# A change to a kernel

A Trainium2 kernel in Tile. Each change is traced through the code before it is run; then its result is given, and at the end why.

## The inputs

From the reference program:

~~~python
kernel_name = 'mk_decoder_preln_d1_seqx_r4_c10cc1'
~~~

The reference program's inputs, by name, type and shape:

~~~text
x: float32 [2, 512, 1024]
pos_BxS: int32 [2, 512]
ctx_1024: float32 [2, 1024, 256]
L0_attn_q_weight: float32 [1024, 1024]
L0_attn_q_scale: float32 [1024]
L0_attn_k_weight: float32 [256, 1024]
L0_attn_k_scale: float32 [256]
L0_attn_v_weight: float32 [256, 1024]
L0_attn_v_scale: float32 [256]
L0_attn_o_weight: float32 [1024, 1024]
L0_attn_o_scale: float32 [1024]
L0_xattn_attn_read_w: float32 [256, 3, 4]
L0_xattn_attn_read_g: float32 [768]
L0_xattn_attn_read_b: float32 [768]
L0_xattn_qkv_w: float32 [3, 256, 256]
L0_xattn_attn_wod_w: float32 [264, 256]
L0_xattn_attn_wab_w: float32 [112, 256]
L0_xattn_attn_wab_b: float32 [112]
L0_xattn_attn_du_w: float32 [256, 8]
L0_xattn_attn_du_b: float32 [256]
L0_xattn_mlp_read_w: float32 [256, 2, 4]
L0_xattn_mlp_read_g: float32 [512]
L0_xattn_mlp_read_b: float32 [512]
L0_xattn_mlp_wod_w: float32 [264, 1024]
L0_xattn_mlp_wab_w: float32 [112, 1024]
L0_xattn_mlp_wab_b: float32 [112]
L0_xattn_mlp_du_w: float32 [256, 8]
L0_xattn_mlp_du_b: float32 [256]
L0_ffn_gate: float32 [8, 16]
L0_ffn_kernel: float32 [1024, 1024]
L0_ffn_bias: float32 [1024]
L0_ffn_lora_A: float32 [16, 32, 1024]
L0_ffn_lora_B: float32 [16, 1024, 32]
L0_ffn_lora_A_shared: float32 [32, 1024]
L0_ffn_lora_B_shared: float32 [1024, 32]
~~~

## The kernel

This version passes the check below. Parts that the changes do not touch are left out, as marked.

~~~python
import math
from contextlib import ExitStack
import numpy as np
import concourse.bass as bass
import concourse.tile as tile
from concourse import mybir
from concourse.masks import make_identity
from concourse._compat import with_exitstack
F32 = mybir.dt.float32
BF16 = mybir.dt.bfloat16
I32 = mybir.dt.int32
AF = mybir.ActivationFunctionType
ALU = mybir.AluOpType
AX = mybir.AxisListType
P = 128
NB = 2
S = 512
NT = S // P
D = 1024
ND = D // P
H = 256
NOUT = H + 112 + 8
EPS = 1e-5
TWO_PI = 2.0 * math.pi
def _head_bits(v, bits):
    m, e = math.frexp(v)
# ... lines 27 to 51 stand in the diff
        e = ctx.enter_context
        self.cp = e(tc.tile_pool(name="const", bufs=1))
        self.sb = e(tc.tile_pool(name="sb", bufs=1))
        self.ps = e(tc.tile_pool(name="ps", bufs=1, space=bass.MemoryType.PSUM))
        dram = e(tc.tile_pool(name="dram", bufs=1, space=bass.MemoryType.DRAM))
        self.kept = [[dram.tile([P, D], F32, name=f"kept{b}{q}") for q in range(NT)] for b in range(NB)]
        self.turn = 0
        self.n = 0
    def _name(self, what):
# ... lines 61 to 71 stand in the diff
        return self.sb.tile(shape, F32, tag=tag, name=self._name(tag), bufs=bufs)
    def const(self, shape, what, dtype=F32, tag=None):
        return self.cp.tile(shape, dtype, tag=tag or what, name=what)
    def bank(self, shape, dtype=F32):
# ... lines 76 to 97 stand in the diff
        self.tc.keep_in_program_order(self.nc.sync.dma_start(out=dst, in_=src))
    def exp_and_log(self):
        self.tc.keep_in_program_order(
            self.nc.scalar.preload_act_table_set("natural_log_exp_and_others")
        )
    def constants(self):
        nc = self.nc
        self.ident = self.const([P, P], "ident")
        make_identity(nc, self.ident)
        self.ident16 = self.const([P, P], "ident16", BF16)
        nc.vector.tensor_copy(self.ident16, self.ident)
        self.ones = self.const([P, P], "ones")
        nc.gpsimd.memset(self.ones, 1.0)
        self.ones16 = self.const([P, P], "ones16", BF16)
# ... lines 112 to 121 left out
        self.parts = [self.const([P, NT, 4, 32], f"parts{i}", BF16) for i in range(2)]
# ... lines 123 to 128 left out
        nc.vector.tensor_reduce(
            self.eye, self.ident.rearrange("p (j r) -> p r j", j=4), AX.X, ALU.add
        )
    def nan_to_num(self, dst, y):
        nc = self.nc
        m = self.row(list(y.shape), I32)
        nc.gpsimd.tensor_scalar(m, y, 0.0, 0.0, ALU.mult, ALU.is_equal)
        nc.gpsimd.tensor_scalar(dst, y, 1e6, -1e6, ALU.min, ALU.max)
        nc.vector.scalar_tensor_tensor(dst, y, 0.0, dst, ALU.max, ALU.min)
        nc.vector.copy_predicated(dst, m, y)
    def statistics(self, parts, n=1):
        nc = self.nc
        mv = self.small([P, n, 2], f"mv{n}")
        for o in range(n):
# ... lines 143 to 163 stand in the diff
            self.evacuate(dst[:, 4 * g : 4 * g + 4, :], self.transposes(src, g))
    def addends(self, d, src):
        nc = self.nc
        rest = self.row(list(src.shape))
        nc.scalar.copy(d[0], src)
        nc.vector.tensor_tensor(rest, src, d[0], ALU.subtract)
        nc.scalar.copy(d[1], rest)
        nc.gpsimd.tensor_tensor(d[2], rest, d[1], ALU.subtract)
# ... lines 172 to 178 stand in the diff
    def maxima(self, q, k, causal, done, before):
        nc = self.nc
        mx = self.small([P, NT, 4], "mx")
        for qt in range(NT):
            nk = (qt + 1) * P if causal else S
            s = self.scores(
                lambda j: q(j, qt * P, (qt + 1) * P), lambda j: k(j, 0, nk), slice(0, nk), not causal
            )
# ... lines 187 to 193 stand in the diff
            yield nk / 512 * 1.1 + 0.1
            t = next(before, None)
            if t is not None:
                yield t
        parts = self.parts[self.flip]
        self.flip = 1 - self.flip
        rest = self.small([P, NT, 4], "rest")
        nc.vector.tensor_scalar(parts[:, :, :, 0], mx, -1.0, None, ALU.mult)
        nc.vector.scalar_tensor_tensor(rest, mx, -1.0, parts[:, :, :, 0], ALU.mult, ALU.subtract)
        nc.vector.tensor_copy(parts[:, :, :, 1], rest)
        nc.vector.tensor_tensor(parts[:, :, :, 2], rest, parts[:, :, :, 1], ALU.subtract)
# ... lines 205 to 211 stand in the diff
            yield 0.4
        return turned()
    def attend(self, dst, q, k, v, shift, scale, causal, before):
        nc = self.nc
        out = self.bank([P, S])
        def probabilities(kt):
            q0 = kt * P if causal else 0
            s = self.scores(
                lambda j: k(j, kt * P, (kt + 1) * P), lambda j: q(j, q0, S), slice(q0, S), False
# ... lines 221 to 233 stand in the diff
            for pr in range(2):
                nc.scalar.activation(p[:, 2 * pr : 2 * pr + 2, q0:], s[pr][:, :, q0:], AF.Exp, scale=scale)
            return p
        width = [1 - kt / NT if causal else 1 for kt in range(NT)]
        p = probabilities(0)
        yield 1.6
        for kt in range(NT):
            if kt + 1 < NT:
                later = probabilities(kt + 1)
# ... lines 243 to 258 stand in the diff
        nc.scalar.copy(av, out)
        return self.finish(dst, av, None if causal else held)
    def finish(self, dst, av, added):
        nc = self.nc
        yield 0.0
        if added is None:
            sums, at = av, 16
# ... lines 266 to 272 stand in the diff
            nc.scalar.copy(sums, t)
# ... lines 274 to 280 stand in the diff
        )
        wide = self.row([P, NT, 4, 32])
        nc.vector.tensor_copy(wide, inv.unsqueeze(3).to_broadcast([P, NT, 4, 32]))
# ... lines 284 to 290 stand in the diff
        yield 0.5
    def binary_weights(self, w, dst, chunk, first):
        nc = self.nc
# ... lines 294 to 332 stand in the diff
        kv = self.slab([P, 2, 2, S])
        v = kv[:, 1].rearrange("p a (c d) -> p (a c) d", d=H)
        self.qkv[b] = (qs, kv, v)
        def features(dst, cols, col):
            t = self.bank([P, S])
            yield from self.accumulating(
                t, [(cols(i), xt[n][:, i, :]) for i in range(ND) for n in range(3)], 0.217
            )
            y = self.row([P, S])
            nc.scalar.activation(y, t, AF.Copy, scale=self.cs[:, col : col + 1])
            self.nan_to_num(dst, y)
        wq, wkv = w
        for c in range(2):
            yield from features(kv[:, 0, c, :], lambda i: wkv[:, i, c * P : (c + 1) * P], 8 + c)
        for q0 in range(0, NT, 2):
            t = self.bank([P, 2, H])
            for q in (q0, q0 + 1):
                yield from self.accumulating(
                    t[:, q - q0, :],
                    [(xt[n][:, i, q * P : (q + 1) * P], wkv[:, i, H:]) for i in range(ND) for n in range(3)],
                    0.11,
                )
            y = self.row([P, 2 * H])
            nc.vector.tensor_tensor(
                y.rearrange("p (a b) -> p a b", a=2), t,
                self.cv.unsqueeze(1).to_broadcast([P, 2, H]), ALU.mult,
            )
            self.nan_to_num(v[:, q0 : q0 + 2, :].rearrange("p a b -> p (a b)"), y)
        for c in range(8):
            yield from features(
                qs[c // 4][:, c % 4, :], lambda i: wq[c // 4][:, i, (c % 4) * P : (c % 4 + 1) * P], c
            )
# ... lines 365 to 375 left out
    def maxima_1(self, b):
        self.shifts[b] = []
        later = self.group(b, 0)
        left = iter(())
        for g in range(8):
            q, k, _ = later
            if g < 7:
                later = self.group(b, g + 1)
            left = yield from self.maxima(q, k, False, self.shifts[b], left)
        yield from left
    def attention_1(self, b):
        nc = self.nc
        at = [self.slab([P, ND, S], BF16) for _ in range(3)]
        self.at[b] = at
        later = self.group(b, 0)
        left = iter(())
        for g in range(8):
            def normalised(av, inv, g=g):
                nc.vector.tensor_tensor(av, av, inv, ALU.mult)
                self.addends([d[:, g, :] for d in at], av)
            q, k, v = later
            if g < 7:
                later = self.group(b, g + 1)
            left = yield from self.attend(
                normalised, q, k, v, self.shifts[b][g], 1.0 / math.sqrt(32.0), False, left
            )
# ... lines 402 to 420 stand in the diff
                yield from self.accumulating(
                    t,
                    [(at[n][:, i, q * P : (q + 1) * P], self.wo[h][:, i, :]) for i in range(ND) for n in range(3)],
                    0.217,
                )
                y = self.row([P, 512])
# ... lines 427 to 435 stand in the diff
        nc, a = self.nc, self.a
        T = NB * NT
        pos = self.const([P, T], "pos", I32)
        self.load(pos, a["pos"])
        work = self.page([P, D])
        used = 0
        def taken(*shape):
            nonlocal used
            n = math.prod(shape)
            used += n
            t = work[:, used - n : used]
            return t if len(shape) == 1 else t.rearrange("p (a b) -> p a b", b=shape[1])
# ... lines 448 to 458 left out
        N = T * 8
# ... lines 460 to 465 left out
        parts = taken(3, N)
        n = taken(3, N)
        high, low = n[:, 0, :], n[:, 1, :]
# ... lines 469 to 501 left out
    def rotation_table(self, b):
        nc = self.nc
        toks = slice(b * NT, (b + 1) * NT)
        sin, cos, neg = (self.sincos[:, i, :].rearrange("p (t f) -> p t f", f=8)[:, toks, :] for i in range(3))
        table = self.slab([P, 3, S])
        for kind, rows in enumerate(((cos, cos, neg, sin), (cos, cos, cos, cos), (neg, sin, neg, sin))):
            pat = self.row([P, NT, 4, 4, 8])
            for i, what in enumerate(rows):
                nc.gpsimd.tensor_copy(pat[:, :, :, i, :], what.unsqueeze(2).to_broadcast([P, NT, 4, 8]))
            pat = pat.rearrange("p t s i f -> p (t s i f)")
            self.evacuate(table[:, kind, :].rearrange("p (t n) -> p t n", n=P), self.transposes(pat, 0))
            yield 0.5
        self.table[b] = table
# ... lines 515 to 542 stand in the diff
                o = dst(c)[:, q * P : (q + 1) * P]
                if self.turn % 2:
                    nc.vector.tensor_scalar(
                        o, t[:, i, :], gb[:, 0, c : c + 1], gb[:, 1, c : c + 1], ALU.mult, ALU.add
                    )
                else:
                    nc.scalar.activation(
                        o, t[:, i, :], AF.Identity, scale=gb[:, 0, c : c + 1], bias=gb[:, 1, c : c + 1]
                    )
            yield 0.12 * m
    def state_weights(self):
        a = self.a
        self.wr1 = self.const([P, 8, 96], "read1", tag="read")
        self.load(self.wr1, a["read1"])
        self.gb1 = self.const([P, 2, 6], "gain1")
        self.load(self.gb1, a["gain1"])
    def state_inputs(self, b):
# ... lines 560 to 573 stand in the diff
        v = self.slab([P, NT, 512])
        for kind, (y, dst) in enumerate(((ys[0], qq), (ys[1], kk), (ys[1], None))):
            w = self.page([P, 2, 512])
            self.load(w, self.a["proj"][:, kind])
            for g in range(4):
                t = self.bank([P, S])
                self.accumulate(t, [(w[:, i, g * P : (g + 1) * P], y[:, i, :]) for i in range(2)])
                to = self.row([P, S]) if dst is None else dst[:, g, :]
                nc.vector.tensor_tensor(to, t, table[:, kind, :], ALU.mult)
                if dst is None:
                    nc.gpsimd.tensor_tensor(kk[:, g, :], kk[:, g, :], to, ALU.add)
                yield 1.7
        w = self.page([P, 2, 512])
# ... lines 587 to 601 left out
    def maxima_2(self, b):
        self.shifts[b] = []
        left = iter(())
        for g in range(4):
            q, k, _ = self.state[b][g]
            left = yield from self.maxima(q, k, True, self.shifts[b], left)
        yield from left
    def attention_2(self, b):
        at = self.slab([P, 4, S])
        self.at[b] = at
        left = iter(())
        for g in range(4):
            q, k, v = self.state[b][g]
            left = yield from self.attend(
                lambda av, inv, g=g: self.nc.vector.tensor_tensor(at[:, g, :], av, inv, ALU.mult),
                q, k, v, self.shifts[b][g], 0.25, True, left,
            )
        yield from left
    def write_weights(self, n, nk):
        a = self.a
        w = [self.slab([P, 4, NOUT]) for _ in range(nk // 4)]
        for i, t in enumerate(w):
            self.load(t, a[f"write{n}"][:, 4 * i : 4 * i + 4])
        if n not in self.small_weights:
            bias = self.const([P, 112], f"bias{n}")
            self.load(bias, a[f"bias{n}"].partition_broadcast(P))
            du = self.const([9, H], f"du{n}")
            self.load(du, a[f"du{n}"])
            self.small_weights[n] = bias, du
        return w, *self.small_weights[n]
    def write_all(self, b, y, nk, weights):
        nc = self.nc
        w, bias, du = weights
        t = self.bank([8, S])
        yield from self.accumulating(t, [(w[i // 4][:, i % 4, H + 112 :], y(i)) for i in range(nk)], 0.856, 2)
        low = self.row([9, S])
        nc.gpsimd.memset(low, 1.0)
        nc.vector.tensor_copy(low[0:8, :], t)
        for q in range(NT):
            toks = slice(q * P, (q + 1) * P)
            t = self.bank([P, 512])
            yield from self.accumulating(
# ... lines 644 to 650 stand in the diff
            nc.scalar.copy(z[:, :H], td)
            nc.vector.tensor_tensor(z[:, H:], t[:, H : H + 48], bias[:, :48], ALU.add)
            nc.vector.tensor_tensor(o[:, H:], t[:, H + 48 : H + 112], bias[:, 48:], ALU.add)
            yield 0.5
            e = self.row([P, H + 48])
            u = self.row([P, H + 48])
            nc.vector.scalar_tensor_tensor(e, z, -1.0, z, ALU.mult, ALU.min)
            nc.scalar.activation(e, e, AF.Exp)
            nc.vector.tensor_scalar(u, e, 1.0, None, ALU.add)
            nc.vector.scalar_tensor_tensor(e, u, -1.0, e, ALU.add, ALU.subtract)
            nc.scalar.activation(u, u, AF.Ln)
            nc.gpsimd.tensor_tensor(u, u, e, ALU.subtract)
            nc.vector.scalar_tensor_tensor(z, z, 0.0, u, ALU.max, ALU.add)
            g = self.small([P, 48], "g")
            nc.vector.tensor_scalar(g, z[:, H:], EPS, None, ALU.add)
            nc.vector.reciprocal(g, g)
            nc.vector.tensor_tensor(g, g, o[:, H : H + 48], ALU.mult)
            self.write(self.tokens(b, q), z[:, :H], z[:, H:], o[:, :H], g, o[:, H + 48 :])
    def write(self, hs, delta, spa, out, g, bskip):
# ... lines 670 to 683 left out
        nc.vector.scalar_tensor_tensor(
# ... lines 685 to 689 left out
            ALU.mult,
        )
        nc.gpsimd.tensor_tensor(n3, n3, out.unsqueeze(2).to_broadcast([P, H, 3]), ALU.mult)
        nc.vector.tensor_tensor(m3, m3, hs[:, :, 0:3], ALU.mult)
        nc.vector.tensor_tensor(hs[:, :, 0:3], m3, n3, ALU.subtract)
        k = self.row([P, H])
        nc.gpsimd.tensor_tensor(
            k.rearrange("p (s r) -> p s r", s=16),
            delta.rearrange("p (s r) -> p s r", s=16),
            bskip.unsqueeze(1).to_broadcast([P, 16, 16]),
            ALU.mult,
        )
        nc.gpsimd.tensor_tensor(k, k, out, ALU.mult)
# ... lines 703 to 713 stand in the diff
        self.load(self.wr2, a["read2"])
        self.gb2 = self.const([P, 2, 4], "gain2")
        self.load(self.gb2, a["gain2"])
# ... lines 717 to 739 stand in the diff
        nc = self.nc
        mt = self.mt[b]
        if b == 0:
            self.w2 = self.write_weights(2, ND)
        yield from self.write_all(b, lambda i: mt[i // 4][:, i % 4, :], ND, self.w2)
        for q in range(NT):
            xs = self.tokens(b, q)
            kept = self.page([P, D])
            self.load(kept, self.kept[b][q][:, :])
            nc.gpsimd.tensor_tensor(xs, xs, kept, ALU.add)
    def factors(self):
        nc, a = self.nc, self.a
        gate = self.const([P, 4, 8], "gate")
# ... lines 753 to 779 left out
        self.be = self.slab([P, 2, D])
        for b in range(2):
            for h in range(2):
# ... lines 783 to 790 left out
                self.evacuate(self.be[:, b, h * 512 : (h + 1) * 512], t)
                yield 3.4
    def dense_weights(self):
        nc, a = self.nc, self.a
        sa = self.page([P, D])
        self.load(sa, a["shared_A"])
        sbt = self.page([P, D])
        self.load(sbt, a["shared_B"])
        self.wk = []
        for h in range(2):
            for g in range(2):
# ... lines 802 to 813 stand in the diff
        self.load(self.bias, a["bias"].partition_broadcast(P))
# ... lines 815 to 832 stand in the diff
                )
        axe = self.row([P, P])
        nc.vector.tensor_copy(axe, t)
        yield 3.6
        for q in range(NT):
            toks = slice(q * P, (q + 1) * P)
            slot = slice(32 * q, 32 * q + 32)
            t = self.pair()
            for h in range(2):
                cols = slice(h * 512, (h + 1) * 512)
                yield from self.accumulating(
                    t[:, h, :],
                    [(xt[i // 4][:, i % 4, toks], self.wk[2 * h + i // 4][:, i % 4, :]) for i in range(ND)]
                    + [(axe[slot, :], self.be[slot, b, cols])],
                    0.86, 3,
                )
            y = self.page([P, D])
            nc.vector.tensor_tensor(
                y.rearrange("p (h n) -> p h n", h=2), t, self.tokens(b, q).rearrange("p (h n) -> p h n", h=2), ALU.add
            )
            self.load(self.out[b * S + q * P : b * S + (q + 1) * P, :], y)
    def build(self):
        a = self.a
# ... lines 856 to 901 stand in the diff
@with_exitstack
def kernel_body(ctx: ExitStack, tc: tile.TileContext, a, out):
    Kernel(ctx, tc, a, out).build()
def _columns(v):
    return v.reshape(-1, P).T
def _rows(w):
    return w.reshape(-1, P, w.shape[1]).transpose(1, 0, 2)
def _read_blocks(w):
    o = w.shape[1]
    blocks = np.zeros((8, 32, 4, o, 32), w.dtype)
# ... lines 912 to 914 left out
def _slots(w, order):
    halves = w.reshape(16, 2, 8, H)
    slots = np.zeros((16, 4, 8, H), w.dtype)
# ... lines 918 to 928 left out
def _layout(inputs):
    g = {k: np.asarray(v) for k, v in inputs.items()}
    at, xa, ff = "L0_attn_", "L0_xattn_", "L0_ffn_"
# ... lines 932 to 967 left out
def kernel(**inputs):
# ... lines 969 to 971 left out
    arrays, args = {}, {}
    for name, v in _layout(inputs).items():
        arrays[f"in_{name}_dram"] = v
        args[name] = nc.dram_tensor(
# ... lines 976 to 982 left out
~~~

## The check

Each version is built for the chip and then run in the instruction-level simulator with its race detector on. The run must end, and the outputs must be finite and agree with the reference within bounds. A version can fail by a data race, a semaphore race, a deadlock, NaN or inf, wrong values, a read of memory that it has not written, or a refusal by the build. The simulator fills memory that was never written with NaN and refuses most reads of bytes that still belong to an earlier tile. Tile gives a tile its slot at its first write; tiles of one tag take their slots in the order in which the code first writes them, while other ready work may be reordered; a deadlock over slots is found when the kernel is built.

## Change 1, to the kernel above

~~~diff
--- before.py
+++ after.py
@@ -27,25 +27,46 @@
     return math.ldexp(math.trunc(m * 2.0**bits), e - bits)
 def _centred(v):
     return v - TWO_PI * round(v / TWO_PI)
-def weave(main, side, share):
+def beside(main, side, share):
     due = 0.0
     for t in main:
+        yield t
         due += t * share
         while side is not None and due > 0:
             t = next(side, None)
             if t is None:
                 side = None
             else:
+                yield t
                 due -= t
     if side is not None:
-        run(side)
-def run(*streams):
-    for stream in streams:
-        for _ in stream:
-            pass
+        yield from side
+def until(stream, spent):
+    while spent > 0:
+        t = next(stream)
+        spent -= t
+        yield t
+def weave(main, side, share):
+    run(beside(main, side, share))
+def run(stream):
+    for _ in stream:
+        pass
 def chain(*streams):
     for stream in streams:
         yield from stream
+def staggered(streams, behind=1):
+    waiting, going = list(streams), []
+    turn = 0
+    while waiting or going:
+        if waiting and turn % behind == 0:
+            going.append(waiting.pop(0))
+        turn += 1
+        for stream in list(going):
+            t = next(stream, None)
+            if t is None:
+                going.remove(stream)
+            else:
+                yield t
 class Kernel:
     def __init__(self, ctx, tc, a, out):
         self.tc, self.nc, self.a, self.out = tc, tc.nc, a, out
@@ -61,11 +82,11 @@
         self.n += 1
         return f"{what}_{self.n}"
     def slab(self, shape, dtype=F32):
-        return self.sb.tile(shape, dtype, tag="slab", name=self._name("slab"), bufs=13)
-    def probs(self, shape):
-        return self.sb.tile(shape, F32, tag="probs", name=self._name("probs"), bufs=4)
+        return self.sb.tile(shape, dtype, tag="slab", name=self._name("slab"), bufs=12)
+    def probs(self, shape, dtype=F32):
+        return self.sb.tile(shape, dtype, tag="probs", name=self._name("probs"), bufs=4)
     def page(self, shape):
-        return self.sb.tile(shape, F32, tag="page", name=self._name("page"), bufs=6)
+        return self.sb.tile(shape, F32, tag="page", name=self._name("page"), bufs=8)
     def row(self, shape, dtype=F32):
         return self.sb.tile(shape, dtype, tag="row", name=self._name("row"), bufs=10)
     def small(self, shape, tag, bufs=4):
@@ -76,22 +97,24 @@
         return self.ps.tile(shape, dtype, tag="bank", name=self._name("bank"), bufs=2)
     def pair(self):
         return self.ps.tile([P, 2, 512], F32, tag="pair", name=self._name("pair"), bufs=3)
-    def evacuate(self, dst, src):
+    def mm(self, *args, **kw):
+        self.tc.keep_in_program_order(self.nc.tensor.matmul(*args, **kw))
+    def turn_block(self, dst, src, ident):
+        self.tc.keep_in_program_order(self.nc.tensor.transpose(dst, src, ident))
+    def evacuate(self, dst, src, by=None):
         self.turn += 1
-        if self.turn % 2:
+        if by == "vector" or by is None and self.turn % 2:
             self.nc.vector.tensor_copy(dst, src)
         else:
             self.nc.scalar.copy(dst, src)
-    def accumulate(self, dst, pairs, pinned=False):
+    def accumulate(self, dst, pairs):
         last = len(pairs) - 1
         for i, (l, r) in enumerate(pairs):
-            m = self.nc.tensor.matmul(dst, lhsT=l, rhs=r, start=i == 0, stop=i == last)
-            if pinned and i == 0:
-                self.tc.keep_in_program_order(m)
+            self.mm(dst, lhsT=l, rhs=r, start=i == 0, stop=i == last)
     def accumulating(self, dst, pairs, each, step=8):
         last = len(pairs) - 1
         for i, (l, r) in enumerate(pairs):
-            self.nc.tensor.matmul(dst, lhsT=l, rhs=r, start=i == 0, stop=i == last)
+            self.mm(dst, lhsT=l, rhs=r, start=i == 0, stop=i == last)
             if (i + 1) % step == 0 or i == last:
                 yield each * (i % step + 1)
     def load(self, dst, src):
@@ -143,21 +166,20 @@
             st = self.small([P, 2, 6], "st")
             for i, piece in enumerate(parts[o]):
                 nc.vector.bn_stats(st[:, i, :], piece)
-            nc.vector.bn_aggr(mv[:, o, :], st)
+            nc.vector.bn_aggr(mv[:, o, :], st[:, : len(parts[o])])
         r = self.small([P, n], f"rstd{n}")
         nc.scalar.activation(r, mv[:, :, 1], AF.Ln, bias=self.eps)
         nc.scalar.activation(r, r, AF.Exp, scale=-0.5)
         return mv, r
     def normalised(self, x):
         mv, r = self.statistics([[x[:, :512], x[:, 512:]]])
-        xn = self.page([P, D])
-        self.nc.vector.tensor_scalar(xn, x, mv[:, 0, 0:1], r, ALU.subtract, ALU.mult)
-        return xn, mv, r
+        self.nc.vector.tensor_scalar(x, x, mv[:, 0, 0:1], r, ALU.subtract, ALU.mult)
+        return mv, r
     def transposes(self, src, g):
         t = self.bank([P, 4, P])
         for i in range(4):
             c = 4 * g + i
-            self.nc.tensor.transpose(t[:, i, :], src[:, c * P : (c + 1) * P], self.ident)
+            self.turn_block(t[:, i, :], src[:, c * P : (c + 1) * P], self.ident)
         return t
     def transposed(self, dst, src):
         for g in range(2):
@@ -172,7 +194,7 @@
     def scores(self, lhs, rhs, width, stop):
         s = [self.pair() for _ in range(2)]
         for j in (2, 0, 1, 3):
-            self.nc.tensor.matmul(
+            self.mm(
                 s[j // 2][:, j % 2, width], lhsT=lhs(j), rhs=rhs(j), start=True, stop=stop
             )
         return s
@@ -187,7 +209,7 @@
             for pr in range(2):
                 if causal:
                     for jj in range(2):
-                        nc.tensor.matmul(
+                        self.mm(
                             s[pr][:, jj, qt * P : nk], lhsT=self.ident16, rhs=self.late[0], start=False, stop=True
                         )
                 nc.vector.tensor_reduce(mx[:, qt, 2 * pr : 2 * pr + 2], s[pr][:, :, :nk], AX.X, ALU.max)
@@ -205,7 +227,7 @@
         def turned():
             t = self.bank([P, NT, P], BF16)
             for qt in range(NT):
-                nc.tensor.transpose(t[:, qt, :], parts[:, qt].rearrange("p j i -> p (j i)"), self.ident16)
+                self.turn_block(t[:, qt, :], parts[:, qt].rearrange("p j i -> p (j i)"), self.ident16)
             shift = self.sb.tile([P, S], BF16, tag="shift", name=self._name("shift"), bufs=8)
             nc.scalar.copy(shift, t.rearrange("p a b -> p (a b)"))
             done.append(shift)
@@ -221,13 +243,13 @@
             )
             for j in range(4):
                 if causal:
-                    nc.tensor.matmul(
+                    self.mm(
                         s[j // 2][:, j % 2, q0 : q0 + P], lhsT=self.ident16, rhs=self.late[1],
                         start=False, stop=False,
                     )
             for j in range(4):
                 r = slice(32 * j, 32 * j + 3)
-                nc.tensor.matmul(
+                self.mm(
                     s[j // 2][:, j % 2, q0:], lhsT=self.ones16[r, :], rhs=shift[r, q0:], start=False, stop=True
                 )
             p = self.probs([P, 4, S])
@@ -243,16 +265,16 @@
                 yield 1.6 * width[kt + 1]
             q0 = kt * P if causal else 0
             for j in range(4):
-                nc.tensor.matmul(
+                self.mm(
                     out[32 * j : 32 * j + 32, q0:], lhsT=v(kt, j), rhs=p[:, j, q0:],
                     start=kt == 0, stop=kt == NT - 1,
                 )
+            yield 1.1 * width[kt]
+            t = next(before, None)
             if not causal and kt:
                 nc.vector.tensor_tensor(p, held, p, ALU.add)
             held = p
-            yield 1.1 * width[kt]
             p = later
-            t = next(before, None)
             if t is not None:
                 yield t
         av = self.row([P, S])
@@ -266,7 +288,7 @@
         else:
             t = self.bank([P, S])
             for j in range(4):
-                nc.tensor.matmul(
+                self.mm(
                     t[32 * j : 32 * j + 32, :], lhsT=self.ones[:, :32], rhs=added[:, j, :], start=True, stop=True
                 )
             sums, at = self.row([P, S]), 0
@@ -274,7 +296,7 @@
             yield 1.1
         t = self.bank([P, S])
         for qt in range(NT):
-            nc.tensor.transpose(t[:, qt * P : (qt + 1) * P], sums[:, qt * P : (qt + 1) * P], self.ident)
+            self.turn_block(t[:, qt * P : (qt + 1) * P], sums[:, qt * P : (qt + 1) * P], self.ident)
         inv = self.small([P, NT, 4], "inv")
         nc.vector.reciprocal(
             inv, t.rearrange("p (a j i) -> p a j i", a=NT, i=32)[:, :, :, at]
@@ -284,7 +306,7 @@
         yield 0.5
         t = self.bank([P, S])
         for qt in range(NT):
-            nc.tensor.transpose(
+            self.turn_block(
                 t[:, qt * P : (qt + 1) * P], wide[:, qt].rearrange("p j i -> p (j i)"), self.ident
             )
         dst(av, t)
@@ -294,39 +316,45 @@
         col = slice(first + chunk, first + chunk + 1)
         wn = self.page([P, D])
         self.load(wn, w[chunk * P : (chunk + 1) * P, :])
-        nc.vector.tensor_reduce(self.mean[:, col], wn, AX.X, ALU.add, apply_absolute_value=True)
+        if first == 12:
+            ab = self.row([P, D], BF16)
+            nc.scalar.activation(ab, wn, AF.Abs, accum_out=self.mean[:, col])
+        else:
+            nc.vector.tensor_reduce(self.mean[:, col], wn, AX.X, ALU.add, apply_absolute_value=True)
         nc.vector.tensor_scalar(self.mean[:, col], self.mean[:, col], 1.0 / D, 1e-8, ALU.mult, ALU.max)
         inv = self.small([P, 1], "inv_mean")
         nc.vector.reciprocal(inv, self.mean[:, col])
         sg = self.row([P, D], BF16)
         nc.scalar.activation(sg, wn, AF.Sign, scale=inv)
         nc.vector.tensor_tensor(self.cs[:, col], self.mean[:, col], self.wscale[:, col], ALU.mult)
+        yield 0.3
         t = self.bank([P, ND, P], BF16)
         for i in range(ND):
-            nc.tensor.transpose(t[:, i, :], sg[:, i * P : (i + 1) * P], self.ident16)
-        self.evacuate(dst, t)
+            self.turn_block(t[:, i, :], sg[:, i * P : (i + 1) * P], self.ident16)
+        self.evacuate(dst, t, by="scalar" if first == 12 else None)
+        yield 0.6
     def scale_rows(self, dst, first, n):
-        nc = self.nc
         for g in range(0, n, 4):
             m = min(4, n - g)
             t = self.bank([P, 4, P])
             for i in range(m):
                 dg = self.row([P, P])
                 c = first + g + i
-                nc.vector.tensor_scalar(dg, self.ident, self.cs[:, c : c + 1], None, ALU.mult)
-                nc.tensor.matmul(t[:, i, :], lhsT=self.ones, rhs=dg, start=True, stop=True)
+                self.nc.vector.tensor_scalar(dg, self.ident, self.cs[:, c : c + 1], None, ALU.mult)
+                self.mm(t[:, i, :], lhsT=self.ones, rhs=dg, start=True, stop=True)
             self.evacuate(dst[:, g * P : (g + m) * P], t[:, :m, :].rearrange("p a b -> p (a b)"))
-    def split_inputs(self, b):
-        xt = [self.slab([P, ND, S], BF16) for _ in range(3)]
-        for q in range(NT):
+            yield 0.3 * m
+    def split_inputs(self, b, xt):
+        def tile_of(q):
             x = self.page([P, D])
             self.load(x, self.a["x"][b * S + q * P : b * S + (q + 1) * P, :])
-            xn, _, _ = self.normalised(x)
+            self.normalised(x)
+            yield 0.5
             for g in range(2):
-                t = self.transposes(xn, g)
+                t = self.transposes(x, g)
                 self.addends([d[:, 4 * g : 4 * g + 4, q * P : (q + 1) * P] for d in xt], t)
-            yield 1.1
-        return xt
+                yield 0.5
+        return staggered([tile_of(q) for q in range(NT)])
     def projections(self, b, xt, w):
         nc = self.nc
         qs = [self.slab([P, 4, S]) for _ in range(2)]
@@ -402,19 +430,20 @@
         yield from left
     def output_weights(self):
         self.wo = [self.slab([P, ND, 512], BF16) for _ in range(2)]
-        for c in range(8):
-            self.binary_weights(self.a["o_weight"], self.wo[c // 4][:, :, (c % 4) * P : (c % 4 + 1) * P], c, 12)
-            yield 0.8
+        yield from staggered(
+            [
+                self.binary_weights(self.a["o_weight"], self.wo[c // 4][:, :, (c % 4) * P : (c % 4 + 1) * P], c, 12)
+                for c in range(8)
+            ]
+        )
         self.co = self.const([P, D], "co")
-        self.scale_rows(self.co, 12, 8)
-        yield 2.0
+        yield from self.scale_rows(self.co, 12, 8)
     def output_1(self, b):
         nc = self.nc
         at = self.at[b]
-        self.x[b] = [self.slab([P, 2, D]) for _ in range(2)]
         for q in range(NT):
-            self.load(self.tokens(b, q), self.a["x"][b * S + q * P : b * S + (q + 1) * P, :])
-        for q in range(NT):
+            x = self.page([P, D])
+            self.load(x, self.a["x"][b * S + q * P : b * S + (q + 1) * P, :])
             for h in range(2):
                 cols = slice(h * 512, (h + 1) * 512)
                 t = self.bank([P, 512])
@@ -427,9 +456,8 @@
                 nc.vector.tensor_tensor(y, t, self.co[:, cols], ALU.mult)
                 clean = self.row([P, 512])
                 self.nan_to_num(clean, y)
-                xs = self.tokens(b, q)[:, cols]
-                nc.gpsimd.tensor_tensor(xs, xs, clean, ALU.add)
-            self.load(self.kept[b][q][:, :], self.tokens(b, q))
+                nc.gpsimd.tensor_tensor(x[:, cols], x[:, cols], clean, ALU.add)
+            self.load(self.kept[b][q][:, :], x)
     def tokens(self, b, q):
         return self.x[b][q // 2][:, q % 2, :]
     def rotations(self):
@@ -515,28 +543,35 @@
     def read(self, x, w, gb, nout, dst, q):
         nc = self.nc
         xt = self.page([P, ND, P])
-        self.transposed(xt, x)
-        yield 1.0
+        for g in range(2):
+            self.evacuate(xt[:, 4 * g : 4 * g + 4, :], self.transposes(x, g))
+            yield 0.5
         n = nout * 32
-        t = self.pair()
-        for c in range(8):
-            at = c % 4 * n
-            nc.tensor.matmul(t[:, c // 4, at : at + n], lhsT=xt[:, c, :], rhs=w[:, c, :], start=True, stop=True)
-        ts = [t[:, h, : 4 * n].rearrange("p (c o h) -> p c o h", c=4, o=nout) for h in range(2)]
-        mv, rstd = self.statistics([[t[:, :, o, :] for t in ts] for o in range(nout)], nout)
-        yield 2.2
         yn = self.page([P, nout, 2, 4, 32])
+        for h in range(2):
+            t = self.bank([P, 4, nout, 32])
+            for c in range(4):
+                self.mm(
+                    t[:, c].rearrange("p o h -> p (o h)"), lhsT=xt[:, 4 * h + c, :], rhs=w[:, 4 * h + c, :],
+                    start=True, stop=True,
+                )
+            for o in range(nout):
+                self.evacuate(yn[:, o, h], t[:, :, o, :])
+            yield n / 128 * 1.0
+        rows = [yn[:, o].rearrange("p a c h -> p (a c h)") for o in range(nout)]
+        mv, rstd = self.statistics([[r] for r in rows], nout)
         for o in range(nout):
-            for h in range(2):
-                nc.vector.tensor_scalar(
-                    yn[:, o, h], ts[h][:, :, o, :], mv[:, o, 0:1], rstd[:, o : o + 1], ALU.subtract, ALU.mult
-                )
+            nc.vector.tensor_scalar(
+                rows[o], rows[o], mv[:, o, 0:1], rstd[:, o : o + 1], ALU.subtract, ALU.mult
+            )
+        yield 0.5
+        yield 0.5
         yn = yn.rearrange("p o a c h -> p (o a c h)")
         for g in range(0, 2 * nout, 4):
             m = min(4, 2 * nout - g)
             t = self.bank([P, 4, P])
             for i in range(m):
-                nc.tensor.transpose(t[:, i, :], yn[:, (g + i) * P : (g + i + 1) * P], self.ident)
+                self.turn_block(t[:, i, :], yn[:, (g + i) * P : (g + i + 1) * P], self.ident)
             for i in range(m):
                 c = g + i
                 self.turn += 1
@@ -560,14 +595,18 @@
         nc = self.nc
         yield from self.rotation_table(b)
         ys = [self.page([P, 2, S]) for _ in range(3)]
-        self.norm[b] = []
-        for q in range(NT):
-            xn, mv, r = self.normalised(self.tokens(b, q))
+        self.norm[b] = {}
+        def tile_of(q):
+            x = self.page([P, D])
+            self.load(x, self.kept[b][q][:, :])
+            mv, r = self.normalised(x)
             keep = self.small([P, 2], "norm", bufs=8)
             nc.vector.tensor_copy(keep[:, 1:2], r)
             nc.vector.tensor_scalar(keep[:, 0:1], mv[:, 0, 0:1], r, -1.0, ALU.mult, ALU.mult)
-            self.norm[b].append(keep)
-            yield from self.read(xn, self.wr1, self.gb1, 3, lambda c: ys[c // 2][:, c % 2, :], q)
+            self.norm[b][q] = keep
+            yield 0.5
+            yield from self.read(x, self.wr1, self.gb1, 3, lambda c: ys[c // 2][:, c % 2, :], q)
+        yield from staggered([tile_of(q) for q in range(NT)], 4)
         table = self.table[b]
         qq = self.slab([P, 4, S])
         kk = self.slab([P, 4, S])
@@ -644,7 +683,7 @@
                 t[:, : H + 112], [(y(i)[:, toks], w[i // 4][:, i % 4, : H + 112]) for i in range(nk)], 0.62, 4
             )
             td = self.bank([P, H])
-            nc.tensor.matmul(td, lhsT=low[:, toks], rhs=du, start=True, stop=True)
+            self.mm(td, lhsT=low[:, toks], rhs=du, start=True, stop=True)
             z = self.row([P, H + 48])
             o = self.row([P, H + 64])
             nc.scalar.copy(o[:, :H], t[:, :H])
@@ -703,11 +742,14 @@
         nc.gpsimd.tensor_tensor(hs[:, :, 3], hs[:, :, 3], k, ALU.add)
     def write_1(self, b):
         nc = self.nc
+        self.x[b] = [self.slab([P, 2, D]) for _ in range(2)]
+        weights = self.write_weights(1, 4)
         for q in range(NT):
             keep = self.norm[b][q]
             xs = self.tokens(b, q)
+            self.load(xs, self.kept[b][q][:, :])
             nc.scalar.activation(xs, xs, AF.Identity, scale=keep[:, 1:2], bias=keep[:, 0:1])
-        yield from self.write_all(b, lambda i: self.at[b][:, i, :], 4, self.write_weights(1, 4))
+        yield from self.write_all(b, lambda i: self.at[b][:, i, :], 4, weights)
     def mlp_weights(self):
         a = self.a
         self.wr2 = self.const([P, 8, 64], "read2", tag="read")
@@ -717,23 +759,27 @@
     def mlp_inputs(self, b):
         if b == 0:
             self.mlp_weights()
-        gu = self.gu[b] = self.slab([P, 4, S])
-        for q in range(NT):
-            yield from self.read(self.tokens(b, q), self.wr2, self.gb2, 2, lambda c: gu[:, c, :], q)
+        gu = self.gu[b] = [self.page([P, 2, S]) for _ in range(2)]
+        yield from staggered(
+            [
+                self.read(self.tokens(b, q), self.wr2, self.gb2, 2, lambda c: gu[c // 2][:, c % 2, :], q)
+                for q in range(NT)
+            ],
+            4,
+        )
     def mlp(self, b):
         nc = self.nc
         gu = self.gu[b]
-        mt = self.mt[b] = [self.slab([P, 4, S]) for _ in range(2)]
+        mt = self.mt[b] = [(self.slab if b else self.probs)([P, 4, S]) for _ in range(2)]
         for c in range(ND):
             cx = self.row([P, 4, P])
             self.load(cx, self.a["ctx"][:, :, c * P : (c + 1) * P])
-            tg = self.bank([P, S])
-            self.accumulate(tg, [(cx[:, i, :], gu[:, i, :]) for i in range(2)], pinned=True)
-            tu = self.bank([P, S])
-            self.accumulate(tu, [(cx[:, 2 + i, :], gu[:, 2 + i, :]) for i in range(2)])
+            t = self.pair()
+            for h in range(2):
+                self.accumulate(t[:, h, :], [(cx[:, 2 * h + i, :], gu[h][:, i, :]) for i in range(2)])
             sg = self.row([P, S])
-            nc.scalar.activation(sg, tg, AF.Silu)
-            nc.vector.tensor_tensor(mt[c // 4][:, c % 4, :], tu, sg, ALU.mult)
+            nc.scalar.activation(sg, t[:, 0, :], AF.Silu)
+            nc.vector.tensor_tensor(mt[c // 4][:, c % 4, :], t[:, 1, :], sg, ALU.mult)
             yield 3.4
         self.exp_and_log()
     def write_2(self, b):
@@ -802,12 +848,16 @@
                 cols = slice(h * 512, (h + 1) * 512)
                 w = self.probs([P, 4, 512])
                 self.load(w, a["kernel"][g * 512 : (g + 1) * 512, cols].rearrange("(i p) o -> p i o", p=P))
+                t = [self.pair() for _ in range(2)]
                 for j in range(4):
                     r = slice(32 * j, 32 * j + 32)
                     i = 4 * g + j
-                    t = self.bank([P, 512])
-                    nc.tensor.matmul(t, lhsT=sa[r, i * P : (i + 1) * P], rhs=sbt[r, cols], start=True, stop=True)
-                    nc.vector.tensor_tensor(w[:, j, :], t, w[:, j, :], ALU.add)
+                    self.mm(
+                        t[j // 2][:, j % 2, :], lhsT=sa[r, i * P : (i + 1) * P], rhs=sbt[r, cols], start=True, stop=True
+                    )
+                for k in range(2):
+                    wp = w[:, 2 * k : 2 * k + 2, :]
+                    nc.vector.tensor_tensor(wp, t[k], wp, ALU.add)
                 self.wk.append(w)
                 yield 1.8
         self.bias = self.page([P, D])
@@ -815,18 +865,22 @@
     def dense(self, b):
         nc = self.nc
         xt = [self.slab([P, 4, S]) for _ in range(2)]
-        for q in range(NT):
+        def tile_of(q):
             xs = self.tokens(b, q)
-            xn, _, _ = self.normalised(xs)
+            mv, r = self.statistics([[xs[:, :512], xs[:, 512:]]])
+            xn = self.page([P, D])
+            nc.vector.tensor_scalar(xn, xs, mv[:, 0, 0:1], r, ALU.subtract, ALU.mult)
+            nc.gpsimd.tensor_tensor(xs, xs, self.bias, ALU.add)
+            yield 0.5
             for g in range(2):
                 self.evacuate(xt[g][:, :, q * P : (q + 1) * P], self.transposes(xn, g))
-            nc.gpsimd.tensor_tensor(xs, xs, self.bias, ALU.add)
-            yield 1.0
+                yield 0.5
+        yield from staggered([tile_of(q) for q in range(NT)])
         t = self.bank([P, P])
         for i in range(ND):
             for q in range(NT):
                 r = (NT * b + q) * 32
-                nc.tensor.matmul(
+                self.mm(
                     t[32 * q : 32 * q + 32, :],
                     lhsT=self.ae[:, i, r : r + 32], rhs=xt[i // 4][:, i % 4, q * P : (q + 1) * P],
                     start=i == 0, stop=i == ND - 1,
@@ -856,46 +910,49 @@
         self.small_weights = {}
         self.qkv, self.shifts, self.at, self.x = {}, {}, {}, {}
         self.table, self.norm, self.state, self.mt, self.gu = {}, {}, {}, {}, {}
+        self.rotations()
+        self.exp_and_log()
         self.constants()
-        self.exp_and_log()
         self.wscale = self.const([P, 20], "wscale")
         self.load(self.wscale, a["w_scales"])
         self.mean = self.const([P, 20], "mean")
         self.cs = self.const([P, 20], "cs")
-        xt = {}
-        def inputs(b):
-            xt[b] = yield from self.split_inputs(b)
-        run(inputs(0))
+        xt = [[make([P, ND, S], BF16) for _ in range(3)] for make in (self.slab, self.probs)]
         wkv = self.slab([P, ND, 512], BF16)
-        for n, first, at in (("k_weight", 8, 0), ("v_weight", 10, H)):
-            for c in range(2):
+        wq = [self.slab([P, ND, 512], BF16) for _ in range(2)]
+        self.cv = self.const([P, H], "cv")
+        keys = staggered(
+            [
                 self.binary_weights(a[n], wkv[:, :, at + c * P : at + (c + 1) * P], c, first)
-        self.cv = self.const([P, H], "cv")
-        self.scale_rows(self.cv, 10, 2)
-        wq = [self.slab([P, ND, 512], BF16) for _ in range(2)]
-        for c in range(8):
-            self.binary_weights(a["q_weight"], wq[c // 4][:, :, (c % 4) * P : (c % 4 + 1) * P], c, 0)
+                for n, first, at in (("k_weight", 8, 0), ("v_weight", 10, H))
+                for c in range(2)
+            ]
+        )
+        queries = staggered(
+            [
+                self.binary_weights(a["q_weight"], wq[c // 4][:, :, (c % 4) * P : (c % 4 + 1) * P], c, 0)
+                for c in range(8)
+            ]
+        )
+        weave(self.split_inputs(0, xt[0]), chain(keys, self.scale_rows(self.cv, 10, 2)), 0.7)
         w = (wq, wkv)
         first = self.projections(0, xt[0], w)
-        def projecting():
-            yield from first
-            yield from inputs(1)
-            yield from self.projections(1, xt[1], w)
-        spent = 0.0
-        while spent < 28.0:
-            spent += next(first)
-        weave(projecting(), self.maxima_1(0), 0.33)
-        weave(self.attention_1(0), self.output_weights(), 0.1)
+        begun = until(first, 28.0)
+        weave(begun, queries, 0.27)
+        weave(
+            chain(first, self.projections(1, xt[1], w)),
+            beside(self.maxima_1(0), chain(self.split_inputs(1, xt[1]), self.output_weights()), 0.35),
+            0.45,
+        )
+        run(self.attention_1(0))
         weave(self.output_1(0), self.maxima_1(1), 0.9)
-        self.rotations()
-        self.exp_and_log()
         self.state_weights()
-        weave(self.attention_1(1), self.state_inputs(0), 0.35)
-        weave(self.output_1(1), self.maxima_2(0), 0.3)
+        weave(self.attention_1(1), self.state_inputs(0), 0.5)
+        weave(self.output_1(1), self.maxima_2(0), 0.35)
         weave(self.attention_2(0), self.state_inputs(1), 1.2)
         weave(chain(self.maxima_2(1), self.factors()), self.write_1(0), 0.3)
         weave(self.attention_2(1), self.mlp_inputs(0), 0.6)
-        weave(self.mlp(0), self.write_1(1), 0.4)
+        weave(self.mlp(0), self.write_1(1), 0.5)
         weave(self.write_2(0), chain(self.dense_weights(), self.mlp_inputs(1)), 0.8)
         weave(chain(self.mlp(1), self.write_2(1)), self.dense(0), 1.0)
         run(self.dense(1))
~~~

### Trace

1. The hunks, in order.
- Helpers: `weave` becomes `run(beside(...))`, with `until` and `staggered` new. They only set the order in which code is emitted.
- Pools: slab 13 to 12, page 6 to 8, and `probs` takes a dtype.
- `mm` and `turn_block` pin every TensorE instruction. `evacuate` gains `by`, and `accumulate` loses `pinned`.
- `normalised` works in place, and `bn_aggr` takes a slice of `st`.
- `attend` moves one `next(before)` and a yield.
- `binary_weights` and `scale_rows` become generators, and the o weights use `Abs` with `accum_out`.
- `split_inputs(b, xt)` fills tiles it is given.
- `output_1`, `state_inputs` and `write_1` go through pages and `kept`.
- `read` stages through `yn`, `mlp` and `dense_weights` use `pair`, and `gu` moves to pages.
- `build` is reordered: `xt[1]` sits in probs, and `split_inputs(1)` moves from the main stream into a side stream.

2. Space. Slab loses one [P,4,S] fp32 tile, 4*512*4 = 8192 B. Page gains two [P,D] fp32 tiles, 2*4096 = 8192 B. The total is unchanged. PSUM holds 2 banks plus 3 pairs of 2 banks, 8 in all, which is all the banks the Trainium skill's PSUM page gives. `xt[1]` is [P,8,512] bf16 = 8192 B, the size of a probs tile, and takes 3 of 4 slots. Nothing overflows.

3. Does `split_inputs(0)` finish before `projections(0)` reads `xt[0]`? `weave(self.split_inputs(0, xt[0]), chain(keys, ...), 0.7)` exhausts both the main and the side, so `xt[0]`, `wkv` and `cv` are all written before `first` is advanced. Closed by that line, since `beside` ends with `yield from side`.

4. Are the query weights written before they are read during `until(first, 28.0)`? `projections` yields per feature 24 matmuls in groups of 8, each 8*0.217 = 1.736. The two K features come to 10.416, the four V parts to 4*24*0.11 = 10.56, in sum 20.976. The five yields after that reach 22.712, 24.448, 26.184, 27.92 and 29.656, so `until` stops in feature c=1 after two of its three yields. At 20.976 the queries have had 0.27*20.976 = 5.66. One `staggered` turn costs 0.3 and each later turn 0.9, so chunks 0 to 5 are evacuated. Chunks 0 and 1 are there in time, and the rest are emitted before that weave returns. This order is sound.

5. The next weave has as main `chain(first, self.projections(1, xt[1], w))` and as side `beside(self.maxima_1(0), chain(self.split_inputs(1, xt[1]), ...), 0.35)` with share 0.45. Formerly `yield from inputs(1)` stood between the two projections in the main stream. That line is gone, so only the shares put the writes of `xt[1]` ahead of their reads. Do they?

6. What the main has left of `first`: one yield of c=1 and three each for c=2..7, that is 19 yields of 1.736, 32.98 in all. The side's credit before the main enters `projections(1)` is 32.98*0.45 = 14.84. In `beside` that credit is spent by maxima and splitting items alike.

7. The work in `split_inputs(1)`: four streams of three steps of 0.5. `staggered` with `behind=1` gives these steps: t0a; t0b, t1a; t0c, t1b, t2a; t1c, t2b, t3a; t2c, t3b; t3c. Step b writes chunks 0..3 of the token columns `q * P : (q + 1) * P`, and step c chunks 4..7. Columns 384:512 are written only by t3b (step 11) and t3c (step 12).

8. Running the inner `beside` by hand. A maxima item costs 1.1+0.1 = 1.2 and earns 0.42; a splitting step costs 0.5.
- Group 0: due goes 0.42, 0.34, 0.26, 0.18, one step each time. Four steps, 6.8 spent.
- Group 1, first item: due 0.10, fifth step, 8.5. The earlier `turned()` yields 0.4, giving 8.9 and due -0.26.
- Second item: due 0.16, sixth step, 10.6. Third: due 0.08, seventh step, 12.3. Fourth: due about 0.0, spent 13.5, perhaps one step by rounding.
- Group 2, first item: 14.7, and the eighth step brings 15.2. If rounding had already given the eighth, spent is 15.2 after the 1.2 item.
The credit of 14.84 is then used up, and eight steps have run: t2b is the last, while t3a, t2c, t3b and t3c are not yet emitted.

9. The main resumes. After the last query's `activation` and `nan_to_num` it enters `projections(1)`, whose first feature emits `xt[n][:, i, :]` for i=0, n=0, all 512 columns, as a matmul's moving operand. Columns 384:512 of chunk 0 come from t3b, which follows later in the code. Could the scheduler move that write up? Tile tracks dependencies from the order in which accesses are emitted, so the later write is a write after a read and must wait for the matmul. It cannot supply it.

10. Could the stream be closer than counted? Each further main yield of a K feature earns 0.781 for the side, and reaching t3c needs four more steps, while the first eight matmuls of the new feature come before any of them. Unseen lines 365 to 375 follow the query loop; the printed loop gives 32.98, and about 14 more main units would be needed there to alter the result.

11. What lies in those bytes? `xt[1]` are the first tiles of the probs tag. `attend` and `dense_weights` take theirs only later, so no earlier tile's data stands there: the bytes were never written. `nan_to_num` on the product might turn the NaN finite, but the matmul has read them already.

12. Remaining places, briefly. `output_weights` takes two slabs when 12 are in use (6 for `xt[0]`, `wkv`, `wq`; 6 for both `qkv`), and the three of `xt[0]` are free once `projections(0)` ends; it starts only after all splitting. `write_1` loads `kept`, which `output_1` stores in earlier code. `read` writes all of `yn[:, o, h]` for h=0,1 before `statistics`. `dense` adds the bias to `xs` after `xn` has been formed, in emitted order. `bn_aggr` over `st[:, :1]` avoids the unwritten second half. The `Abs` with `accum_out` writes [P,1] fp32 in SBUF, legal for ScalarE.

13. Weighing: the premature read of `xt[1]` follows from emission order alone and holds on every schedule. It comes early in the kernel, before anything doubtful over slots. The forecast is a read of never-written SBUF by the first K-feature matmuls of batch 1, with NaN as the neighbouring way of its being reported.

Verdict before the run: it reads memory that it has not written, or goes out of bounds (chance of passing: 6 in 100).

### Result

The version deadlocked.

~~~text
DeadlockException: Deadlock detected!
Tile probs_1542_7676 (needed by I-7677, InstDMACopy from kernel.py::121) is waiting for a slot of tag 'probs' of pool 'sb' (bufs=4); all of that tag's slots are held by probs_1460_7382, probs_1461_7383, probs_1536_7652, probs_1539_7664.
Tile pair_1547_7691 (needed by I-7694, InstMatmult from kernel.py::101) is waiting for a slot of tag 'pair' of pool 'ps' (bufs=3); all of that tag's slots are held by pair_1543_7678, pair_1544_7679, pair_1546_7690.
If the tiles on a line above must be live at the same time, raise bufs= for their tag or give some of them another tag.
  line 1036, in kernel: with tile.TileContext(nc) as tc:
~~~

## Trying a fix

No trace step counts probs in the final phases. The change put `mt` of batch 0 there: probs_1460 and probs_1461. `dense_weights` needs four lasting probs tiles; probs_1536 and probs_1539 fill the tag, so the load of probs_1542 waits for the last matmuls of `write_2(0)`. Its pairs 1543 and 1544 await that load's addition; the fourth group takes 1546 and needs 1547. That matmul, pinned by `mm`, precedes the remaining matmuls of `write_2(0)`, which alone free `mt`: a cycle. All four groups are emitted before the first 8 main units end. `mt` therefore needs other slots. Slabs suffice; reordering `dense_weights` behind `mlp_inputs(1)` would still overlap. Separately, step 9's missing order for `xt[1]` is restored: `projections(1)` must follow all splitting, through one shared generator.

~~~diff
--- before.py
+++ after.py
@@ -771,5 +771,5 @@
         nc = self.nc
         gu = self.gu[b]
-        mt = self.mt[b] = [(self.slab if b else self.probs)([P, 4, S]) for _ in range(2)]
+        mt = self.mt[b] = [self.slab([P, 4, S]) for _ in range(2)]
         for c in range(ND):
             cx = self.row([P, 4, P])
@@ -940,7 +940,8 @@
         begun = until(first, 28.0)
         weave(begun, queries, 0.27)
+        split = self.split_inputs(1, xt[1])
         weave(
-            chain(first, self.projections(1, xt[1], w)),
-            beside(self.maxima_1(0), chain(self.split_inputs(1, xt[1]), self.output_weights()), 0.35),
+            chain(first, split, self.projections(1, xt[1], w)),
+            beside(self.maxima_1(0), chain(split, self.output_weights()), 0.35),
             0.45,
         )
~~~

Probs then holds only the four kernel tiles in the last phases, so no pair waits on `mt`. In slabs, `mlp(0)` beside `write_1(1)` needs four for `x`, two for `mt`, one each for `w`, `at` and `be`, and likely one for `ae`: 10 of 12. The final phase stays at likely 12. The shared generator is drained before batch 1 projects, whichever stream advances it. The main risk is an unseen slab or a value fault that the build error hid. Chance of passing: 77 in 100.

The patched version passed the check.

The run confirms that both hunks together pass; neither was tested alone, and the patched version was not run on a chip. The patch cures the slot cycle and gives up the place of `mt` for batch 0 in probs; emitting `dense_weights` after `write_2(0)` is another place to mend, at the price of their overlap. Draining `split` before `projections(1)` puts every write of `xt[1]` ahead of its reads. The slab for `ae` rested on left-out lines.

## Why change 1 failed

More tiles alive at once than a tag has slots end in a deadlock when the wait for a slot reaches a pinned matmul that stands before the pinned readers that would free the slot. Here the wait begins in probs and reaches a pinned matmul only through the pairs: the matmul itself waits for a slot of `pair`, not of probs. This follows from `bufs=4`, `keep_in_program_order` and the message. Before the change `mt` was a slab and these matmuls were not pinned. For `xt[1]` the rule is that a read takes only writes emitted before it; a share of a weave guarantees no such order.

On a chip. The build stops while the instructions are being ordered, so no program exists and nothing reaches a chip.

The trace in hindsight. Step 2 went wrong at "Nothing overflows": it counted the probs tag for `xt[1]` alone and added bytes, not lifetimes. Step 1 listed `dense_weights` only for its use of `pair`; no step visited `mt` moving to probs, nor the weave that overlaps it with `dense_weights`. Listing the takers of the tag that are alive in that weave gives 2 + 4 against 4.

Step 13 put the early read before "anything doubtful over slots", but a slot deadlock stops the build before anything is simulated.

The recount of steps 6 to 8 holds: 32.98 × 0.45 = 14.84 buys eight splitting steps. The premature read of `xt[1]` is therefore likely a second fault, which no run showed by itself. The patched version lacks it: its `chain(first, split, ...)` exhausts the splitting before `projections(1, ...)` starts.

To carry over. When a change moves tiles to another tag and pins matmuls in program order, list every taker of that tag whose life overlaps under the new weave. Check that the last readers of the old tiles are emitted before every pinned instruction that waits for their slots, directly or through a slot of another tag.
